# A change to a kernel

A Trainium2 kernel in Tile for eight cores. Each change is traced through the code before it is run; then its result is given, and at the end why.

## The inputs

From the reference program:

~~~python
kernel_name = 'mk_xattn_seq_d1_seqx_r2_03d48e'
~~~

The reference program's inputs, by name, type and shape, before any split over the cores:

~~~text
x: bfloat16 [4, 1024, 1024]
ctx_2048: bfloat16 [4, 1601, 1024]
mask_Bx1xSxS2_ff0: bfloat16 [4, 1, 1024, 1601]
L0_xattn_Wq: bfloat16 [1024, 1024]
L0_xattn_bq: bfloat16 [1024]
L0_xattn_Wk: bfloat16 [1024, 256]
L0_xattn_bk: bfloat16 [256]
L0_xattn_Wv: bfloat16 [1024, 256]
L0_xattn_bv: bfloat16 [256]
L0_xattn_Wo: bfloat16 [1024, 1024]
L0_xattn_bo: bfloat16 [1024]
L0_xattn_gamma: bfloat16 [1024]
L0_xattn_beta: bfloat16 [1024]
~~~

## The kernel

This version passes the check below.

~~~python
from contextlib import ExitStack
from concourse import bass, mybir
from concourse.libnrt import PhysicalAddress, logical_to_physical_core_id
from concourse.kernels.custom_comms.mesh import tile_mesh_allgather_device
from concourse.masks import make_identity
from concourse.replica_groups import get_dma_mask_from_physical
F32 = mybir.dt.float32
BF16 = mybir.dt.bfloat16
AF = mybir.ActivationFunctionType
ALU = mybir.AluOpType
P = 128
S = 1601
NS = 13
H = 1024
LB = 4
EPS = 1e-6
NARMS = 128
PB = 22
PB2 = 17
SCALE = 32 ** -0.5
RZ_LO, RZ_HI = 1e-30, 1e20
MASK_OFF, MASK_LO, MASK_HI = -300.0, -60.0, 20.0
def input_shard_spec():
    return {
        "x": (("core_a", "core_b"), "hbm", None),
        "ctx_2048": (("core_a", "core_b"), None, None),
        "mask_Bx1xSxS2_ff0": (("core_a", "core_b"), None, "hbm", None),
    }
def rows(s):
    return min(P, S - s * P)
def kernel(tc, ins, outs):
    nc = tc.nc
    x = ins["x"][0]
    ctx = ins["ctx_2048"][0]
    mask = ins["mask_Bx1xSxS2_ff0"][0, 0]
    wq, wk, wv, wo = (ins["L0_xattn_W" + c] for c in "qkvo")
    bq, bk, bv, bo = (ins["L0_xattn_b" + c] for c in "qkvo")
    gamma, beta = ins["L0_xattn_gamma"], ins["L0_xattn_beta"]
    out = outs[0]
    outer = ExitStack()
    es = ExitStack()
    with outer:
        const = outer.enter_context(tc.sbuf_pool(name="const", bufs=1))
        late = outer.enter_context(ExitStack())
        ec = es.enter_context
        outer.push(es)
        two = ec(tc.sbuf_pool(name="two", bufs=2))
        four = ec(tc.sbuf_pool(name="four", bufs=4))
        pp = ec(tc.sbuf_pool(name="pp", bufs=PB))
        ps_s = ec(tc.psum_pool(name="ps_s", bufs=3))
        ps_m = ec(tc.psum_pool(name="ps_m", bufs=1))
        x_sb = const.tile([P, LB, H], BF16, name="x_sb")
        wqp = const.tile([P, 2, 8, 4, P], BF16, name="wqp")
        wk_sb = const.tile([P, 8, 256], BF16, name="wk_sb")
        wv_sb = const.tile([P, 8, 256], BF16, name="wv_sb")
        brow = const.tile([10, P], BF16, name="brow")
        bvb = const.tile([P, 256], BF16, name="bvb")
        ctxT = const.tile([P, 8, NS * P], BF16, name="ctxT")
        KT = const.tile([P, 2, NS * P], BF16, name="KT")
        V = const.tile([P, NS + 1, 8, 34], BF16, name="V")
        vlast = const.tile([16, 2, 16, 34], BF16, name="vlast")
        klast = const.tile([P, 2, 64], BF16, name="klast")
        kpat = const.tile([P, 68], BF16, name="kpat")
        biasc = const.tile([P, 10], F32, name="biasc")
        mhalf = const.tile([P, 1], F32, name="mhalf")
        epst = const.tile([P, 1], F32, name="epst")
        rzall = const.tile([P, LB, 32], F32, name="rzall")
        mok = const.tile([P, 2, LB, 2], F32, name="mok")
        mcnt = const.tile([P, 3, LB, 2], F32, name="mcnt")
        ones = const.tile([P, 1], BF16, name="ones")
        okm = const.tile([P, 2 * LB * 32 + 4 * LB], F32, name="okm")
        flags = const.tile([1, 8, 16], F32, name="flags")
        ident = const.tile([P, P], BF16, name="ident")
        blocks = [(i * P, P) for i in range(LB)]
        NB = len(blocks)
        recv = [nc.dram_tensor(f"recv{i}", [8, n, H], BF16) for i, (_, n) in enumerate(blocks)]
        cc = ec(tc.collective(replica_groups=[list(range(8))], shared_outs=[r[:] for r in recv] + [flags[:]], sems=NB + 7))
        ec(tc.manual_schedule())
        early = ExitStack()
        outer.push(early)
        pp2 = early.enter_context(tc.sbuf_pool(name="pp2", bufs=PB2, side="right"))
        ps2 = ExitStack()
        outer.push(ps2)
        ps_x = [ps2.enter_context(tc.psum_pool(name="ps_x", bufs=1))]
        x_r = x.rearrange("(b p) h -> p b h", p=P)
        wq_r = wq[:, :].rearrange("(k p) n -> p k n", p=P)
        wk_r = wk[:, :].rearrange("(k p) n -> p k n", p=P)
        wv_r = wv[:, :].rearrange("(k p) n -> p k n", p=P)
        wo_r = wo[:, :].rearrange("(k p) n -> p k n", p=P)
        ld = nc.sync.dma_start
        ctx_nat = {}
        mask_nat = {}
        wq_st = {}
        def load_ctx(s):
            t = pp2.tile([P, H], BF16, name="q")
            ctx_nat[s] = t
            n = rows(s)
            ld(out=t[:n, :], in_=ctx[s * P : s * P + n, :])
        def load_mask(lb):
            t = two.tile([P, S], BF16, name="maskn")
            mask_nat[lb] = t
            ld(out=t[:], in_=mask[lb * P : (lb + 1) * P, :])
        def load_x(lb):
            ld(out=x_sb[:, lb, :], in_=x_r[:, lb, :])
        def load_wq(c, i):
            t = pp2.tile([P, H], BF16, name="q")
            wq_st[c, i] = t
            ld(out=t[:].rearrange("p (k n) -> p k n", k=2), in_=wq_r[:, 2 * i : 2 * i + 2, c * 512 : c * 512 + 512])
        def perm_wq(c, k, op):
            op(wqp[:, c, k].rearrange("p g (j d) -> p g j d", j=4), wq_st[c, k // 2][:, (k % 2) * 512 : (k % 2) * 512 + 512].rearrange("p (j g d) -> p g j d", j=4, g=4))
        ld(out=brow[0:4, :].rearrange("g (j d) -> g j d", j=4), in_=bq[0:512].rearrange("(j g d) -> g j d", j=4, g=4))
        ld(out=brow[4:8, :].rearrange("g (j d) -> g j d", j=4), in_=bq[512:1024].rearrange("(j g d) -> g j d", j=4, g=4))
        ld(out=brow[8:10, :], in_=bk[:].rearrange("(c n) -> c n", c=2))
        load_ctx(0)
        ld(out=wk_sb[:], in_=wk_r)
        load_x(0)
        for i in range(4):
            load_wq(0, i)
        load_ctx(1)
        load_mask(0)
        load_ctx(2)
        load_ctx(3)
        load_ctx(4)
        ld(out=bvb[:], in_=bv[None, :].to_broadcast([P, 256]))
        ld(out=wv_sb[:], in_=wv_r)
        for s in range(5, 9):
            load_ctx(s)
        load_x(1)
        for i in range(4):
            load_wq(1, i)
        warm = const.tile([P, 512], BF16, name="warm")[:]
        nc.vector.memset(warm, 0.0)
        make_identity(nc, ident[:])
        nc.vector.memset(V[:, :, :, 32:33], 1.0)
        nc.vector.memset(mhalf[:], -0.5)
        nc.vector.memset(ones[:], 1.0)
        nc.vector.memset(epst[:], EPS)
        nc.gpsimd.memset(kpat[:], 0.0)
        for j in range(4):
            nc.gpsimd.memset(kpat[32 * j : 32 * j + 32, :].rearrange("p (g w) -> p g w", w=17)[:, :, 4 * j : 4 * j + 1], 1.0)
        for c in range(2):
            nc.gpsimd.tensor_copy(vlast[:, c, :, 32:33], ident[:16, :16, None])
        xT = {}
        QT = {}
        emT = {}
        onat = {}
        flip = [0]
        now = [-1]
        def misc(shape, dt):
            flip[0] ^= 1
            pool = ps_x[0] if ps_x and flip[0] else ps_m
            return pool.tile(shape, dt, name="m")
        def chunks(n, cost, fn):
            return [(cost, lambda i=i: fn(i)) for i in range(n)]
        def warmup(n):
            t = ps_s.tile([P, 2, 512], F32, name="s")
            for i in range(n):
                nc.tensor.matmul(t[:, i % 2, :], warm[:, 0:P], warm, start=True, stop=True)
        def bias_item():
            t = misc([P, 10], BF16)
            nc.tensor.transpose(t[:], brow[:], ident[:10, :10])
            nc.vector.tensor_copy(biasc[:], t[:])
        def xt_item(lb, op=nc.vector.tensor_copy):
            def f(i):
                t = misc([P, 8, P], BF16)
                for k in range(8):
                    nc.tensor.transpose(t[:, k, :], x_sb[:, lb, k * P : (k + 1) * P], ident[:])
                xT[lb] = four.tile([P, 8, P], BF16, name="xT")
                op(xT[lb][:], t[:])
            return chunks(1, 1024, f)
        def ct_item(s, op=nc.vector.tensor_copy):
            def f(i):
                n = rows(s)
                t = misc([P, 8, P], BF16)
                src = ctx_nat.pop(s)
                for k in range(8):
                    nc.tensor.transpose(t[:, k, :n], src[:n, k * P : (k + 1) * P], ident[:n, :n])
                op(ctxT[:, :, s * P : s * P + n], t[:, :, :n])
            return chunks(1, 1024, f)
        def q_item(lb, c):
            st = {}
            def f(i):
                if i == 0:
                    st["t"] = misc([P, 4, P], F32)
                t = st["t"]
                for k in (2 * i, 2 * i + 1):
                    for g in range(4):
                        nc.tensor.matmul(t[:, g, :], wqp[:, c, k, g, :], xT[lb][:, k, :], start=(g == 0 and k == 0), stop=(g == 3 and k == 7))
                if i == 3:
                    q = two.tile([P, 4, P], BF16, name="QT", bufs=3)
                    QT[lb, c] = q
                    nc.vector.tensor_tensor(q[:], t[:], biasc[:, 4 * c : 4 * c + 4, None].to_broadcast([P, 4, P]), ALU.add)
            return chunks(4, 1024, f)
        def qg_item(lb, c, g):
            def f(i):
                t = misc([P, P], F32)
                for k in range(8):
                    nc.tensor.matmul(t[:], wqp[:, c, k, g, :], xT[lb][:, k, :], start=k == 0, stop=k == 7)
                if g == 0:
                    QT[lb, c] = two.tile([P, 4, P], BF16, name="QT", bufs=3)
                nc.vector.tensor_scalar(QT[lb, c][:, g, :], t[:], biasc[:, 4 * c + g : 4 * c + g + 1], None, ALU.add)
            return chunks(1, 1024, f)
        def k_item(ss, c):
            st = {}
            def f(i):
                if i == 0:
                    st["t"] = misc([P, 4, P], F32)
                t = st["t"]
                s = ss[i]
                n = rows(s)
                for k in range(8):
                    nc.tensor.matmul(t[:, i, :n], wk_sb[:, k, c * P : (c + 1) * P], ctxT[:, k, s * P : s * P + n], start=(i == 0 and k == 0), stop=(i == len(ss) - 1 and k == 7))
                if i == len(ss) - 1:
                    w = sum(rows(a) for a in ss)
                    nc.vector.tensor_scalar(KT[:, c, ss[0] * P : ss[0] * P + w], t[:].rearrange("p a b -> p (a b)")[:, 0:w], biasc[:, 8 + c : 9 + c], None, ALU.add)
                    if ss[-1] == NS - 1:
                        nc.vector.tensor_tensor(klast[:, c, :], kpat[:, 0:64], KT[:, c, S - 1 : S].to_broadcast([P, 64]), ALU.mult)
            return chunks(len(ss), 1024, f)
        v_done = {}
        def v_item(ss, c):
            st = {}
            def f(i):
                if i == 0:
                    st["t"] = misc([P, 4, P], F32)
                t = st["t"]
                s = ss[i]
                n = rows(s)
                for k in range(8):
                    nc.tensor.matmul(t[:n, i, :], ctxT[:, k, s * P : s * P + n], wv_sb[:, k, c * P : (c + 1) * P], start=(i == 0 and k == 0), stop=(i == len(ss) - 1 and k == 7))
                if i == len(ss) - 1:
                    m = len(ss)
                    nc.vector.tensor_tensor(
                        V[:n, ss[0] : ss[0] + m, 4 * c : 4 * c + 4, 0:32],
                        t[:n, 0:m, :].rearrange("p a (h d) -> p a h d", h=4),
                        bvb[:n, None, c * P : (c + 1) * P].to_broadcast([n, m, P]).rearrange("p a (h d) -> p a h d", h=4),
                        ALU.add,
                    )
                    v_done.update({(x, c): now[0] for x in ss if x != NS - 1})
            return chunks(len(ss), 1024, f)
        def vtail_item(c):
            def f(i):
                t = misc([P, 2, P], F32)
                c0 = c * P
                for k in range(8):
                    nc.tensor.matmul(t[64:128, 0, 0:64], ctxT[:, k, S - 65 : S - 1], wv_sb[:, k, c0 + 64 : c0 + 128], start=k == 0, stop=k == 7)
                for k in range(8):
                    nc.tensor.matmul(t[:16, 1, :], ctxT[:, k, S - 1 : S].to_broadcast([P, 16]), wv_sb[:, k, c0 : c0 + P], start=k == 0, stop=k == 7)
                nc.vector.tensor_tensor(
                    V[64:128, NS, 4 * c + 2 : 4 * c + 4, 0:32],
                    t[64:128, 0, 0:64].rearrange("p (h d) -> p h d", h=2),
                    bvb[64:128, c0 + 64 : c0 + 128].rearrange("p (h d) -> p h d", h=2),
                    ALU.add,
                )
                row = two.tile([16, P], BF16, name="vrow", bufs=1)
                nc.vector.tensor_tensor(row[:], t[:16, 1, :], bvb[:16, c0 : c0 + P], ALU.add)
                nc.vector.tensor_tensor(
                    vlast[:, c, :, 0:32].rearrange("p (j g) d -> p j g d", g=4),
                    row[:].rearrange("p (j d) -> p j d", j=4)[:, :, None, :].to_broadcast([16, 4, 4, 32]),
                    ident[:16, :16].rearrange("p (j g) -> p j g", g=4)[:, :, :, None].to_broadcast([16, 4, 4, 32]),
                    ALU.mult,
                )
                v_done[NS - 1, c] = now[0]
            return chunks(1, 1536, f)
        def m_item(lb, half):
            def f(i):
                if half == 0:
                    emT[lb] = four.tile([P, NS + 1, P], BF16, name="emT")
                t = misc([P, 8, P], BF16)
                mk = mask_nat[lb]
                for i in range(8 if half == 0 else 4):
                    s0 = (8 * half + i) * P
                    nc.tensor.transpose(t[:, i, :], mk[:, s0 : s0 + P], ident[:])
                if half == 1:
                    nc.tensor.transpose(t[0:64, 4, :], mk[:, S - 65 : S - 1], ident[:])
                    nc.tensor.transpose(t[64:128, 4, :], mk[:, S - 65 : S - 1], ident[:])
                    nc.tensor.transpose(t[:, 5, :], mk[:, S - 1 : S].to_broadcast([P, P]), ident[:])
                n = 8 if half == 0 else 6
                nc.scalar.activation(emT[lb][:, 8 * half : 8 * half + n, :], t[:, 0:n, :], AF.Exp)
            return chunks(1, 1024 if half == 0 else 896, f)
        def mask_range(lb, i):
            hf, kind = divmod(i, 3)
            m = mask_nat[lb][:, hf * 801 : min(S, hf * 801 + 801)]
            d = two.tile([P, 801], BF16, name="mscr", bufs=1)[:, 0 : min(801, S - hf * 801)]
            acc = mcnt[:, kind, lb, hf : hf + 1]
            if kind == 0:
                nc.vector.tensor_scalar(d, m, MASK_LO, 0.0, ALU.is_lt, ALU.add, accum_out=acc)
            elif kind == 1:
                nc.vector.tensor_scalar(d, m, MASK_OFF, 0.0, ALU.is_le, ALU.add, accum_out=acc)
            else:
                nc.vector.tensor_scalar(d, m, MASK_HI, 0.0, ALU.is_gt, ALU.add, accum_out=acc)
        def mask_ok():
            nc.vector.tensor_tensor(mok[:, 0], mcnt[:, 0], mcnt[:, 1], ALU.is_equal)
            nc.vector.tensor_scalar(mok[:, 1], mcnt[:, 2], 0.0, None, ALU.is_equal)
        phases = [(lb, c) for c in range(2) for lb in range(LB)]
        steps = [(ph, s) for ph in range(8) for s in range(NS)]
        NT = len(steps)
        first = [ph * NS for ph in range(8)]
        s_ps = {}
        p_sb = {}
        def scores(t, fill=0):
            ph, s = steps[t]
            lb, c = phases[ph]
            n = rows(s)
            tl = [ps_s.tile([P, 2, 512], F32, name="s") for _ in range(2)]
            for _ in range(fill):
                nc.tensor.matmul(tl[0][:, 0, :], ident[:], warm, start=True, stop=True)
            if s == NS - 1:
                for j in range(4):
                    r = slice(32 * j, 32 * j + 32)
                    o = slice(64 * (j // 2), 64 * (j // 2) + 64)
                    nc.tensor.matmul(tl[0][o, j % 2, :], KT[r, c, S - 65 : S - 1], QT[lb, c][r].rearrange("p g l -> p (g l)"), start=True, stop=True)
                for g in range(4):
                    nc.tensor.matmul(tl[1][:16, 0, 0:P], klast[:, c, 16 * g : 16 * g + 16], QT[lb, c][:, g, :], start=g == 0, stop=g == 3)
                s_ps[t] = tl
                return
            for j in range(4):
                r = slice(32 * j, 32 * j + 32)
                nc.tensor.matmul(tl[j // 2][:n, j % 2, :], KT[r, c, s * P : s * P + n], QT[lb, c][r].rearrange("p g l -> p (g l)"), start=True, stop=True)
            s_ps[t] = tl
        def expo(t, h):
            ph, s = steps[t]
            n = rows(s)
            pool = pp2 if (t < NS and h == 1) else pp
            p = pool.tile([P, 8, P], BF16, name="q" if pool is pp2 else "p")
            p_sb[t, h] = p
            if s == NS - 1:
                if h == 0:
                    nc.scalar.activation(p[:].rearrange("p a l -> p (a l)"), s_ps[t][0][:].rearrange("p a l -> p (a l)"), AF.Exp, scale=SCALE)
                else:
                    nc.scalar.activation(p[:16, 0, :], s_ps[t][1][:16, 0, 0:P], AF.Exp, scale=SCALE)
                return
            nc.scalar.activation(p[:n].rearrange("p a l -> p (a l)"), s_ps[t][h][:n].rearrange("p a l -> p (a l)"), AF.Exp, scale=SCALE)
        def on_pool(t, h):
            return h == 1 and t < NT - 6 and steps[t][1] != NS - 1 and (t < 13 or t % 2 == 1)
        def mult(t, h):
            ph, s = steps[t]
            lb = phases[ph][0]
            n = rows(s)
            p = p_sb[t, h]
            eng = nc.gpsimd if on_pool(t, h) else nc.vector
            if s == NS - 1:
                if h == 0:
                    eng.tensor_tensor(p[:], p[:], emT[lb][:, s, None, :].to_broadcast([P, 8, P]), ALU.mult)
                else:
                    eng.tensor_tensor(p[:16, 0, :], p[:16, 0, :], emT[lb][:16, NS, :], ALU.mult)
                return
            eng.tensor_tensor(p[:n], p[:n], emT[lb][:n, s, None, :].to_broadcast([n, 8, P]), ALU.mult)
        av_ps = {}
        av_done = {}
        def av_chunk(ph, h, t):
            lb, c = phases[ph]
            s = steps[t][1]
            n = rows(s)
            if s == 0:
                pool = ps_m if (ph, h) == (7, 1) else av_pool[0]
                av_ps[ph, h] = pool.tile([P, 8, 33], F32, name="m")
            a = av_ps[ph, h]
            if s == NS - 1:
                p = p_sb[t, 0]
                q = p_sb[t, 1]
                if h == 1:
                    p_sb.pop((t, 0))
                    p_sb.pop((t, 1))
                o = slice(64 * h, 64 * h + 64)
                for i in range(8):
                    nc.tensor.matmul(a[:, i, :], p[o, i, :], V[o, s + h, 4 * c + 2 * h + i // 4, 0:33], start=False, stop=False)
                nc.tensor.matmul(a[:], q[:16, 0, :], vlast[:, c, 8 * h : 8 * h + 8, 0:33], start=False, stop=True)
            else:
                p = p_sb.pop((t, h))
                for i in range(8):
                    nc.tensor.matmul(a[:, i, :], p[:n, i, :], V[:n, s, 4 * c + 2 * h + i // 4, 0:33], start=(s == 0 and i == 0), stop=False)
            if s == NS - 1:
                if lb not in onat:
                    onat[lb] = four.tile([P, 32, 32], BF16, name="onat")
                h0 = 16 * c + 8 * h
                rz = rzall[:, lb, h0 : h0 + 8, None]
                nc.vector.reciprocal(rz, a[:, :, 32:33])
                nc.vector.tensor_tensor(onat[lb][:, h0 : h0 + 8, :], a[:, :, 0:32], rz.to_broadcast([P, 8, 32]), ALU.mult)
                av_done[ph, h] = now[0]
        oT = {}
        yt = {}
        stt = {}
        L = {}
        def open_late():
            early.close()
            L["one"] = lp = late.enter_context(tc.sbuf_pool(name="late", bufs=1, side="right"))
            L["two"] = late.enter_context(tc.sbuf_pool(name="late2", bufs=2, side="right"))
            for nm, shape in (("wo", [P, 8, H]), ("bo", [P, H]), ("ga", [P, H]), ("be", [P, H])):
                L[nm] = lp.tile(shape, BF16, name="l_" + nm)
            ld(out=L["wo"][:], in_=wo_r)
            for nm, src in (("bo", bo), ("ga", gamma), ("be", beta)):
                ld(out=L[nm][:], in_=src[None, :].to_broadcast([P, H]))
        def ot_part(lb, k0, k1, t, op):
            if lb not in oT:
                oT[lb] = L["two"].tile([P, 8, P], BF16, name="oT", bufs=3)
            o = onat[lb][:].rearrange("p h d -> p (h d)")
            for k in range(k0, k1):
                nc.tensor.transpose(t[:, k - k0, :], o[:, k * P : (k + 1) * P], ident[:])
            op(oT[lb][:, k0:k1, :], t[:, 0 : k1 - k0, :])
        def ot_item(lb, k0, k1):
            return chunks(1, 128 * (k1 - k0), lambda i: ot_part(lb, k0, k1, misc([P, 8, P], BF16), nc.vector.tensor_copy))
        def xb_pre(lb):
            yt[lb] = two.tile([P, H], F32, name="yt", bufs=1)
            nc.gpsimd.tensor_tensor(yt[lb][:], x_sb[:, lb, :], L["bo"][:], ALU.add)
        def op_item(lb, hf):
            st = {}
            cs = slice(hf * 512, hf * 512 + 512)
            def f(i):
                if i == 0:
                    st["t"] = misc([P, 512], F32)
                t = st["t"]
                for k in (2 * i, 2 * i + 1):
                    nc.tensor.matmul(t[:], oT[lb][:, k, :], L["wo"][:, k, cs], start=k == 0, stop=k == 7)
                if i == 3:
                    if hf == 0:
                        stt[lb] = two.tile([P, 2, 6], F32, name="stt")
                    nc.vector.tensor_tensor(yt[lb][:, cs], t[:], yt[lb][:, cs], ALU.add)
                    nc.vector.bn_stats(stt[lb][:, hf, :], yt[lb][:, cs])
                    if hf == 1:
                        finish(lb)
            return chunks(4, 1024, f)
        yc = {}
        def pre_item(hf):
            lb = LB - 1
            st = {}
            cs = slice(hf * 512, hf * 512 + 512)
            def f(i):
                if i == 0:
                    st["t"] = misc([P, 512], F32)
                t = st["t"]
                if i == 0:
                    nc.tensor.matmul(t[:], ident[:], x_sb[:, lb, cs], start=True, stop=False)
                    nc.tensor.matmul(t[:], ident[:], L["bo"][:, cs], start=False, stop=False)
                else:
                    for k in (2 * i - 2, 2 * i - 1):
                        nc.tensor.matmul(t[:], oT[lb][:, k, :], L["wo"][:, k, cs], start=False, stop=k == 3)
                if i == 2:
                    if hf == 0:
                        yc["hi"] = L["one"].tile([P, H], BF16, name="ychi")
                        yc["lo"] = L["one"].tile([P, H], BF16, name="yclo")
                    nc.vector.tensor_copy(yc["hi"][:, cs], t[:])
                    nc.vector.tensor_tensor(yc["lo"][:, cs], t[:], yc["hi"][:, cs], ALU.subtract)
            return chunks(3, 1024, f)
        def yc_add(o, hf):
            cs = slice(hf * 512, hf * 512 + 512)
            nc.tensor.matmul(o, ident[:], yc["hi"][:, cs], start=True, stop=False)
            nc.tensor.matmul(o, ident[:], yc["lo"][:, cs], start=False, stop=False)
        def moments(lb):
            mv = two.tile([P, 2], F32, name="mv")
            nc.vector.bn_aggr(mv[:], stt[lb][:].rearrange("p a b -> p (a b)"))
            ve = two.tile([P, 1], F32, name="ve")
            nc.vector.tensor_scalar(ve[:], mv[:, 1:2], EPS, None, ALU.add)
            rs = two.tile([P, 1], F32, name="rs")
            nc.gpsimd.tensor_tensor(rs[:], ve[:], mhalf[:], ALU.pow)
            return mv, rs
        dveq = []
        def finish(lb):
            y = yt[lb]
            ob = L["two"].tile([P, H], BF16, name="ob")
            st = {}
            def mom():
                st["m"] = moments(lb)
            def center(cs):
                nc.vector.scalar_tensor_tensor(y[:, cs], y[:, cs], st["m"][0][:, 0:1], L["ga"][:, cs], ALU.subtract, ALU.mult)
            def shift(cs):
                nc.vector.scalar_tensor_tensor(ob[:, cs], y[:, cs], st["m"][1][:, 0:1], L["be"][:, cs], ALU.mult, ALU.add)
            dveq.append(mom)
            for f in (center, shift):
                for cs in (slice(0, 512), slice(512, 1024)):
                    dveq.append(lambda f=f, cs=cs: f(cs))
            dveq.append(lambda: gather(lb, ob))
            if lb < LB - 2:
                dveq.append(lambda: xb_pre(lb + 1))
        def gather(blk, ob):
            r0, n = blocks[blk]
            last = blk == NB - 1
            for arm in tc.SwitchCoreId([mybir.EngineType.Pool, mybir.EngineType.SP], n=NARMS):
                rank = arm.logical % 8
                first_id = arm.logical - rank
                phys = [logical_to_physical_core_id(first_id + r, arm.node_id_4, trn_type="TRN2") for r in range(8)]
                masks = [get_dma_mask_from_physical(phys[r], phys[0]) for r in range(8)]
                if rank == 0:
                    nc.sync.dma_start(out=out[0, r0 : r0 + n, :], in_=ob[:n])
                    if blk == 0:
                        cc.wait_entry_barrier(synchronizes=[recv[blk][:]])
                    if not last:
                        total = sum(bin(m).count("1") for m in masks[1:])
                        cc.wait_inc(cc.sems[blk], total, acquire=[recv[blk][:]])
                    for r in range(1, 8):
                        if last:
                            cc.wait_inc(cc.sems[blk + r - 1], bin(masks[r]).count("1"), acquire=[recv[blk][r]])
                        b = (r % 2) * 512 + r0
                        nc.sync.dma_start(out=out[r // 2, b : b + n, :], in_=recv[blk][r])
                else:
                    to = PhysicalAddress.from_phys(phys[0])
                    sem = cc.sems[blk + rank - 1 if last else blk]
                    cc.remote_dma(recv[blk][rank], ob[:n], remote_sem=sem, pid=to.pnc, routing_id=to.rid, dma_engine_mask=masks[rank])
        def true_max_path():
            with ExitStack() as fs:
                fe = fs.enter_context
                sb = fe(tc.sbuf_pool(name="f_sb", bufs=2))
                psa = fe(tc.psum_pool(name="f_psa", bufs=4))
                psb = fe(tc.psum_pool(name="f_psb", bufs=2))
                fe(tc.manual_schedule())
                mine = nc.dram_tensor("f_mine", [LB * P, H], BF16)
                every = nc.dram_tensor("f_every", [8 * LB * P, H], BF16)
                for lb in range(LB):
                    mk = sb.tile([P, S], BF16, name="mk")
                    nc.sync.dma_start(out=mk[:], in_=mask[lb * P : (lb + 1) * P, :])
                    t = psa.tile([P, 8, P], BF16, name="pa")
                    for k in range(8):
                        nc.tensor.transpose(t[:, k, :], x_sb[:, lb, k * P : (k + 1) * P], ident[:])
                    xt = sb.tile([P, 8, P], BF16, name="xt")
                    nc.vector.tensor_copy(xt[:], t[:])
                    on = sb.tile([P, 32, 32], BF16, name="on")
                    for c in range(2):
                        t = psa.tile([P, 4, P], F32, name="pa")
                        for g in range(4):
                            for k in range(8):
                                nc.tensor.matmul(t[:, g, :], wqp[:, c, k, g, :], xt[:, k, :], start=(g == 0 and k == 0), stop=(g == 3 and k == 7))
                        q = sb.tile([P, 4, P], BF16, name="q")
                        nc.vector.tensor_tensor(q[:], t[:], biasc[:, 4 * c : 4 * c + 4, None].to_broadcast([P, 4, P]), ALU.add)
                        for j in range(4):
                            for g in range(4):
                                r = slice(32 * j, 32 * j + 32)
                                sc = sb.tile([P, S], F32, name="sc")
                                for s0 in range(0, S, 512):
                                    n = min(512, S - s0)
                                    t = psa.tile([P, 512], F32, name="pa")
                                    nc.tensor.matmul(t[:, :n], q[r, g, :], KT[r, c, s0 : s0 + n], start=True, stop=True)
                                    nc.vector.scalar_tensor_tensor(sc[:, s0 : s0 + n], t[:, :n], SCALE, mk[:, s0 : s0 + n], ALU.mult, ALU.add)
                                top = sb.tile([P, 1], F32, name="top")
                                nc.vector.tensor_reduce(top[:], sc[:], mybir.AxisListType.X, ALU.max, negate=True)
                                pr = sb.tile([P, S], BF16, name="pr")
                                nc.scalar.activation(pr[:], sc[:], AF.Exp, bias=top[:])
                                pT = sb.tile([P, NS, P], BF16, name="pT")
                                for ss in (range(0, 8), range(8, NS)):
                                    t = psa.tile([P, 8, P], BF16, name="pa")
                                    for i, s in enumerate(ss):
                                        n = rows(s)
                                        nc.tensor.transpose(t[:n, i, :], pr[:, s * P : s * P + n], ident[:])
                                        nc.vector.tensor_copy(pT[:n, s, :], t[:n, i, :])
                                a = psb.tile([P, 33], F32, name="pb")
                                for s in range(NS):
                                    n = rows(s)
                                    nc.tensor.matmul(a[:], pT[:n, s, :], V[:n, s, 4 * c + j, 0:33], start=s == 0, stop=s == NS - 1)
                                rz = sb.tile([P, 1], F32, name="rz")
                                nc.vector.reciprocal(rz[:], a[:, 32:33])
                                nc.vector.tensor_scalar(on[:, 16 * c + 4 * j + g, :], a[:, 0:32], rz[:], None, ALU.mult)
                    t = psa.tile([P, 8, P], BF16, name="pa")
                    for k in range(8):
                        nc.tensor.transpose(t[:, k, :], on[:].rearrange("p h d -> p (h d)")[:, k * P : (k + 1) * P], ident[:])
                    ot = sb.tile([P, 8, P], BF16, name="ot")
                    nc.vector.tensor_copy(ot[:], t[:])
                    y = sb.tile([P, H], F32, name="y")
                    st = sb.tile([P, 2, 6], F32, name="st")
                    nc.vector.tensor_tensor(y[:], x_sb[:, lb, :], L["bo"][:], ALU.add)
                    for hf in range(2):
                        cs = slice(hf * 512, hf * 512 + 512)
                        t = psa.tile([P, 512], F32, name="pa")
                        for k in range(8):
                            nc.tensor.matmul(t[:], ot[:, k, :], L["wo"][:, k, cs], start=k == 0, stop=k == 7)
                        nc.vector.tensor_tensor(y[:, cs], t[:], y[:, cs], ALU.add)
                        nc.vector.bn_stats(st[:, hf, :], y[:, cs])
                    mv = sb.tile([P, 2], F32, name="mv")
                    nc.vector.bn_aggr(mv[:], st[:].rearrange("p a b -> p (a b)"))
                    rs = sb.tile([P, 1], F32, name="rs")
                    nc.vector.tensor_scalar(rs[:], mv[:, 1:2], EPS, None, ALU.add)
                    nc.gpsimd.tensor_tensor(rs[:], rs[:], mhalf[:], ALU.pow)
                    nc.vector.scalar_tensor_tensor(y[:], y[:], mv[:, 0:1], L["ga"][:], ALU.subtract, ALU.mult)
                    ob = sb.tile([P, H], BF16, name="ob")
                    nc.vector.scalar_tensor_tensor(ob[:], y[:], rs[:, 0:1], L["be"][:], ALU.mult, ALU.add)
                    nc.sync.dma_start(out=mine[lb * P : (lb + 1) * P, :], in_=ob[:])
                tile_mesh_allgather_device(tc, every[:], mine[:], replica_groups=[list(range(8))])
                nc.sync.dma_start(out=out[:, :, :].rearrange("b l h -> (b l) h"), in_=every[:])
        NZ = LB * 32
        fl = {}
        def check_z(c0, c1):
            z = rzall[:].rearrange("p a h -> p (a h)")[:, c0:c1]
            nc.gpsimd.tensor_scalar(okm[:, c0:c1], z, RZ_LO, None, ALU.is_ge)
            nc.gpsimd.tensor_scalar(okm[:, NZ + c0 : NZ + c1], z, RZ_HI, None, ALU.is_le)
        def check_early():
            check_z(0, NZ - 16)
            nc.gpsimd.tensor_copy(okm[:, 2 * NZ :], mok[:].rearrange("p a b c -> p (a b c)"))
        def check_last():
            check_z(NZ - 16, NZ)
            okr = okm[:, 0 : 2 * NZ].rearrange("p (a z) -> p a z", a=2)
            ok = const.tile([P, 2], F32, name="oke")
            fl["ok"] = ok
            nc.vector.tensor_reduce(ok[:, 0:1], okr[:, :, 0 : NZ - 16], mybir.AxisListType.XY, ALU.min)
            nc.vector.tensor_reduce(ok[:, 1:2], okm[:, 2 * NZ :], mybir.AxisListType.X, ALU.min)
            okr = okm[:, 0 : 2 * NZ].rearrange("p (a z) -> p a z", a=2)
            okl = const.tile([P, 1], F32, name="okl")
            nc.vector.tensor_reduce(okl[:], okr[:, :, NZ - 16 : NZ], mybir.AxisListType.XY, ALU.min)
            nc.vector.tensor_tensor(okl[:], okl[:], fl["ok"][:, 0:1], ALU.mult)
            okb = const.tile([P, 1], BF16, name="okb")
            nc.vector.tensor_tensor(okb[:], okl[:], fl["ok"][:, 1:2], ALU.mult)
            fl["okb"] = okb
        def send_flag():
            t = ps_m.tile([1, 1], F32, name="m")
            nc.tensor.matmul(t[:], fl["okb"][:], ones[:], start=True, stop=True)
            mine = const.tile([1, 16], F32, name="mine")
            nc.vector.tensor_copy(mine[:], t[:].to_broadcast([1, 16]))
            cc.remote_dma_broadcast_einops(flags[:], mine[:], remote_sem=cc.sems[NB + 6], repeat="R p f -> S p R f")
        def recv_flag():
            cc.wait_inc(cc.sems[NB + 6], 16, acquire=[flags[:]])
            low = const.tile([1, 1], F32, name="low")
            nc.vector.tensor_reduce(low[:], flags[:, :, 0], mybir.AxisListType.X, ALU.min)
            bad = const.tile([1, 1], mybir.dt.int32, name="bad")
            nc.vector.tensor_scalar(bad[:], low[:], float(P), None, ALU.is_lt)
            return bad
        def run(item):
            for _, f in item:
                f()
        warmup(10)
        bias_item()
        run(ct_item(0))
        run(k_item([0], 0))
        run(xt_item(0))
        for k in range(8):
            perm_wq(0, k, nc.vector.tensor_copy if k % 2 == 0 else nc.scalar.copy)
        run(q_item(0, 0))
        scores(0)
        work = []
        def add(e, d, item, ready=None):
            work.append([e, d, item, ready])
        for t in range(11):
            add(t, t + 1 if t < 4 else t, k_item([t + 2], 0))
            if t + 3 < NS:
                add(t, t + 1 if t < 4 else t, ct_item(t + 3))
            if t == 4:
                add(t, t + 1, xt_item(1))
            if t in (5, 6, 8, 9):
                add(t, t + 1, qg_item(1, 0, (5, 6, 8, 9).index(t)))
        made = {}
        def mark(key, item):
            c, f = item[-1]
            def g():
                f()
                made[key] = now[0]
            item[-1] = (c, g)
            return item
        def after(key, gap=2, also=None):
            return lambda: now[0] >= made.get(key, 999) + gap and (also is None or also())
        def done(ph):
            return lambda: av_done.get((ph, 1), 999) < now[0]
        quads = [(0, 1, 2, 3), (4, 5, 6, 7), (8, 9, 10, 11), (12,)]
        add(11, 12, m_item(1, 0))
        add(11, 13, m_item(1, 1))
        for ss in ((0, 1), (2, 3), (4, 5), (6, 7)):
            add(11, 99, v_item(ss, 0))
        add(13, 99, xt_item(2))
        for ss in ((8, 9), (10, 11), (12,)):
            add(11, 99, v_item(ss, 0))
        add(11, 99, vtail_item(0))
        add(17, 24, q_item(2, 0))
        add(21, 25, m_item(2, 0))
        add(21, 26, m_item(2, 1))
        add(23, 35, xt_item(3))
        add(26, 48, k_item(quads[0], 1))
        add(27, 37, q_item(3, 0))
        add(32, 38, m_item(3, 0))
        add(32, 39, m_item(3, 1))
        add(34, 50, q_item(0, 1))
        add(36, 53, k_item(quads[1], 1))
        add(39, 54, v_item(quads[0], 1))
        add(44, 57, k_item(quads[2], 1))
        add(47, 58, v_item(quads[1], 1))
        add(50, 61, k_item(quads[3], 1))
        add(52, 63, q_item(1, 1))
        add(54, 66, v_item(quads[2], 1))
        add(57, 68, v_item(quads[3], 1))
        add(57, 69, vtail_item(1))
        add(60, 76, q_item(2, 1))
        add(65, 999, mark("o0", ot_item(0, 0, 8)), done(4))
        add(65, 999, op_item(0, 0), after("o0"))
        add(65, 999, op_item(0, 1))
        add(70, 999, mark("o3", ot_item(3, 0, 4)))
        add(73, 89, q_item(3, 1))
        add(74, 999, pre_item(0))
        add(74, 999, pre_item(1))
        add(78, 999, mark("o1", ot_item(1, 0, 8)), done(5))
        add(78, 999, op_item(1, 0), after("o1"))
        add(78, 999, op_item(1, 1))
        add(91, 999, mark("o2", ot_item(2, 0, 8)), done(6))
        add(91, 999, op_item(2, 0), after("o2", 1, lambda: not dveq))
        add(91, 999, op_item(2, 1))
        av = [(ph, h, ph * NS + s) for ph in range(8) for h in range(2) for s in range(NS) if (ph, h) != (7, 1)]
        av7 = [(7, 1, 7 * NS + s) for s in range(NS)]
        side = {}
        def at(t, f, *a):
            side.setdefault(t, []).append((f, a))
        for s in range(9, NS):
            at(s - 8, load_ctx, s)
        at(4, load_mask, 1)
        for i in range(8):
            at(14 + i, perm_wq, 1, i, nc.vector.tensor_copy)
        at(12, load_x, 2)
        at(12, load_x, 3)
        at(18, load_mask, 2)
        at(28, load_mask, 3)
        for lb in range(LB):
            at(50 + 6 * lb, load_mask, lb)
            for i in range(6):
                at(54 + 6 * lb + i, mask_range, lb, i)
        at(78, mask_ok)
        at(NT - 4, check_early)
        at(63, xb_pre, 0)
        av_pool = []
        AV_START = 12
        def v_ok(a, t):
            return v_done.get((steps[a[2]][1], phases[a[0]][1]), 999) < t
        opening = [False]
        def av_ready(a, t):
            ph, h, ta = a
            lag = 4 if on_pool(ta, h) else 3 - (h == 0 and steps[ta][1] != NS - 1)
            if t >= NT - 6:
                lag = 2
            return t >= AV_START and ta + lag <= t and v_ok(a, t) and (ta != first[ph] or (ph, h) == (7, 1) or (opening[0] and max(av_done.values(), default=-1) < t))
        def run_av(t, n):
            used = 0
            while av and n > 0 and av_ready(av[0], t):
                if not av_pool:
                    ps2.close()
                    ps_x.clear()
                    av_pool.append(ec(tc.psum_pool(name="ps_a", bufs=1)))
                av_chunk(*av.pop(0))
                used += 264
                n -= 1
            while av7 and n > 0 and not work and av_ready(av7[0], t):
                av_chunk(*av7.pop(0))
                used += 264
                n -= 1
            return used
        def step_work(t, budget):
            now[0] = t
            for f, a in side.get(t, ()):
                f(*a)
            ended = 0
            for _ in range(2 if t >= first[7] else 1):
                if dveq:
                    dveq.pop(0)()
            backlog = len(p_sb)
            eager = t >= first[6] and (not work or not av or av[0][0] < 7)
            opening[0] = False
            left = budget - run_av(t, 7 if eager else 2 if backlog < 18 or t >= first[7] else 3 if backlog < 26 else 4)
            while work:
                e, d, item, ready = work[0]
                late_ = any(w[1] <= t for w in work)
                if not late_ and (e > t or left < 512 or (ready and not ready()) or ended >= (3 if ps_x else 1)):
                    break
                c, f = item.pop(0)
                f()
                left -= c
                if not item:
                    work.pop(0)
                    ended += 1
            opening[0] = True
            left -= run_av(t, max(2, int(left // 264)))
            return budget - left
        def p_room(t, h):
            cap = PB - 1
            while sum(1 for k in p_sb if not (k[0] < NS and k[1] == 1)) >= cap and not (t < NS and h == 1):
                if av and v_ok(av[0], 998):
                    if not av_pool:
                        run_av(t, 1)
                    else:
                        av_chunk(*av.pop(0))
                else:
                    run(work.pop(0)[2])
        now[0] = 0
        for f, a in side.pop(0, ()):
            f(*a)
        expo(0, 0)
        run(ct_item(1))
        expo(0, 1)
        run(m_item(0, 0))
        run(k_item([1], 0))
        scores(1)
        run(m_item(0, 1))
        run(ct_item(2))
        mult(0, 0)
        for t in range(1, NT):
            if t == 40:
                open_late()
            p_room(t, 0)
            expo(t, 0)
            mult(t - 1, 1)
            used = step_work(t, 1000 if t > NS and steps[t][1] == NS - 1 else 2200)
            if t + 1 < NT:
                scores(t + 1, max(0, -(-(1100 - used) // 512)) if steps[t][1] != NS - 1 else 0)
            p_room(t, 1)
            expo(t, 1)
            mult(t, 0)
        mult(NT - 1, 1)
        lb = LB - 1
        while work or dveq:
            while dveq:
                dveq.pop(0)()
            if work:
                run(work.pop(0)[2])
        sq = two.tile([P, 1], F32, name="sq")
        nc.scalar.activation(sq[:], epst[:], AF.Sqrt)
        both = ps_s.tile([P, 2, 512], F32, name="s")
        yp = [both[:, 0, :]]
        spare = both[:, 1, :]
        yc_add(yp[0], 0)
        def dummy(n):
            for _ in range(n):
                nc.tensor.matmul(spare, ident[:], x_sb[:, 0, 0:512], start=True, stop=True)
        dummy(2)
        while len(av) > 1:
            av_chunk(*av.pop(0))
        dummy(2)
        while av:
            av_chunk(*av.pop(0))
        yp.append(ps_s.tile([P, 2, 512], F32, name="s")[:, 0, :])
        yc_add(yp[1], 1)
        while len(av7) > 1:
            av_chunk(*av7.pop(0))
        stt[lb] = two.tile([P, 2, 6], F32, name="stt")
        fresh = ps_s.tile([P, 2, 8, P], BF16, name="s")
        for k0 in (4, 6):
            ot_part(lb, k0, k0 + 2, fresh[:, (k0 - 4) // 2], nc.scalar.copy)
            if av7:
                av_chunk(*av7.pop(0))
            for hf in range(2):
                for k in (k0, k0 + 1):
                    nc.tensor.matmul(yp[hf], oT[lb][:, k, :], L["wo"][:, k, hf * 512 : hf * 512 + 512], start=False, stop=k == 7)
                if k0 == 6:
                    nc.vector.bn_stats(stt[lb][:, hf, :], yp[hf])
        mv = two.tile([P, 2], F32, name="mv")
        nc.vector.bn_aggr(mv[:], stt[lb][:].rearrange("p a b -> p (a b)"))
        sd = two.tile([P, 1], F32, name="sd")
        nc.scalar.activation(sd[:], mv[:, 1:2], AF.Sqrt, bias=epst[:])
        rs = two.tile([P, 1], F32, name="rs")
        nc.vector.reciprocal(rs[:], sd[:])
        nm = two.tile([P, 1], F32, name="nm")
        nc.vector.scalar_tensor_tensor(nm[:], mv[:, 0:1], -1.0, rs[:], ALU.mult, ALU.mult)
        ob = L["two"].tile([P, H], BF16, name="ob")
        nn = L["two"].tile([P, H], BF16, name="oT", bufs=3)
        y = two.tile([P, H], F32, name="yt", bufs=1)
        A, B, C = slice(0, 512), slice(512, 768), slice(768, 1024)
        nc.scalar.activation(nn[:, C], yp[1][:, 256:512], AF.Identity, scale=rs[:, 0:1], bias=nm[:, 0:1])
        nc.scalar.activation(nn[:, B], yp[1][:, 0:256], AF.Identity, scale=rs[:, 0:1], bias=nm[:, 0:1])
        nc.gpsimd.tensor_tensor(nn[:, C], nn[:, C], L["ga"][:, C], ALU.mult)
        nc.gpsimd.tensor_tensor(ob[:, C], nn[:, C], L["be"][:, C], ALU.add)
        nc.vector.scalar_tensor_tensor(y[:, A], yp[0], mv[:, 0:1], L["ga"][:, A], ALU.subtract, ALU.mult)
        nc.vector.scalar_tensor_tensor(ob[:, A], y[:, A], rs[:, 0:1], L["be"][:, A], ALU.mult, ALU.add)
        nc.vector.tensor_tensor(nn[:, B], nn[:, B], L["ga"][:, B], ALU.mult)
        nc.vector.tensor_tensor(ob[:, B], nn[:, B], L["be"][:, B], ALU.add)
        check_last()
        gather(NB - 1, ob)
        send_flag()
        bad = recv_flag()
        es.close()
        unsafe = nc.values_load(bad[0:1, 0:1], min_val=0, max_val=1, skip_runtime_bounds_check_because="the comparison yields 0 or 1")
        with tc.If(unsafe != 0, preferred_fallthrough_block=False):
            true_max_path()
~~~

## The check

Each version is built for the chip and then run in the instruction-level simulator with its race detector on. The run must end, and the outputs must be finite and agree with the reference within bounds. A version can fail by a data race, a semaphore race, a deadlock, NaN or inf, wrong values, a read of memory that it has not written, or a refusal by the build. The simulator fills memory that was never written with NaN and refuses most reads of bytes that still belong to an earlier tile. Tile gives a tile its slot at its first write; tiles of one tag take their slots in the order in which the code first writes them, while other ready work may be reordered; a deadlock over slots is found when the kernel is built.

## Change 1, to the kernel above

~~~diff
--- before.py
+++ after.py
@@ -711,6 +711,7 @@
         def v_ok(a, t):
             return v_done.get((steps[a[2]][1], phases[a[0]][1]), 999) < t
         opening = [False]
+        partial = [False]
         def av_ready(a, t):
             ph, h, ta = a
             lag = 4 if on_pool(ta, h) else 3 - (h == 0 and steps[ta][1] != NS - 1)
@@ -721,15 +722,17 @@
             used = 0
             while av and n > 0 and av_ready(av[0], t):
                 if not av_pool:
+                    if partial[0]:
+                        return used
                     ps2.close()
                     ps_x.clear()
                     av_pool.append(ec(tc.psum_pool(name="ps_a", bufs=1)))
                 av_chunk(*av.pop(0))
-                used += 264
+                used += 400
                 n -= 1
             while av7 and n > 0 and not work and av_ready(av7[0], t):
                 av_chunk(*av7.pop(0))
-                used += 264
+                used += 400
                 n -= 1
             return used
         def step_work(t, budget):
@@ -743,7 +746,7 @@
             backlog = len(p_sb)
             eager = t >= first[6] and (not work or not av or av[0][0] < 7)
             opening[0] = False
-            left = budget - run_av(t, 7 if eager else 2 if backlog < 18 or t >= first[7] else 3 if backlog < 26 else 4)
+            left = budget - run_av(t, 5 if eager else 2 if backlog < 18 or t >= first[7] else 3 if backlog < 26 else 4)
             while work:
                 e, d, item, ready = work[0]
                 late_ = any(w[1] <= t for w in work)
@@ -752,22 +755,24 @@
                 c, f = item.pop(0)
                 f()
                 left -= c
+                partial[0] = bool(item)
                 if not item:
                     work.pop(0)
                     ended += 1
             opening[0] = True
-            left -= run_av(t, max(2, int(left // 264)))
+            left -= run_av(t, max(1, int(left // 400)))
             return budget - left
         def p_room(t, h):
             cap = PB - 1
             while sum(1 for k in p_sb if not (k[0] < NS and k[1] == 1)) >= cap and not (t < NS and h == 1):
-                if av and v_ok(av[0], 998):
+                if av and v_ok(av[0], 998) and (av_pool or not partial[0]):
                     if not av_pool:
                         run_av(t, 1)
                     else:
                         av_chunk(*av.pop(0))
                 else:
                     run(work.pop(0)[2])
+                    partial[0] = False
         now[0] = 0
         for f, a in side.pop(0, ()):
             f(*a)
@@ -786,9 +791,9 @@
             p_room(t, 0)
             expo(t, 0)
             mult(t - 1, 1)
-            used = step_work(t, 1000 if t > NS and steps[t][1] == NS - 1 else 2200)
+            used = step_work(t, 1200 if t > NS and steps[t][1] == NS - 1 else 2500)
             if t + 1 < NT:
-                scores(t + 1, max(0, -(-(1100 - used) // 512)) if steps[t][1] != NS - 1 else 0)
+                scores(t + 1, max(0, -(-(1300 - used) // 512)) if steps[t][1] != NS - 1 else 0)
             p_room(t, 1)
             expo(t, 1)
             mult(t, 0)
~~~

### Trace

1. Diff, in order.
- `partial = [False]`: a new Python flag, touching no memory.
- `run_av`: returns instead of closing `ps2` (the `ps_x` bank) while `partial[0]` is set; an AV chunk costs 400 instead of 264.
- `step_work`: eager count 7 to 5; `partial[0] = bool(item)`; trailing count `max(1, left // 400)`.
- `p_room`: the first AV opening also needs `not partial[0]`; a forced item clears the flag.
- Main loop: budgets 1200/2500, filler target 1300.
No shape, tag or semaphore changes; only emission order, the number of fillers and the pool that `misc` picks for some tiles do.

2. Early trips, t=1 to 10. Does the larger budget pull an item forward past its producer? At t=1, `k_item([2])` and `ct_item(3)` leave 2500-2048=452 < 512, so the loop breaks (it was 152 before). Trips 4 to 7 go negative on deadlines. t=10 takes `qg` and k12 and leaves 452, and `m_item(1,0)` has e=11. The order through t=10 is unchanged, so the KT, ctx and `pp2` order holds.

3. t=11: m(1,0) leaves 1476 and m(1,1) leaves 580. 580 ≥ 512, so the first chunk of `v_item((0,1),0)` now starts and its PSUM tile stays live across the step. That is new. t=12: it ends (`v_done`=12), and the (2,3) item's first chunk leaves 452, partial. t=13: `v_ok` holds since 12 < 13, but the flag is set and `run_av` returns. t=14: the same with (6,7). t=15: (6,7) ends, `xt_item(2)` runs whole and sets the flag False, left is 452, and the trailing count is 1: `ps2.close()` happens with no half-filled tile.
Could `ps_x` close under a live accumulation? No: `if partial[0]: return used` covers every route, and `p_room` has its own test.

4. Does `p` overflow while AV waits until 15? Non-`pp2` tiles before expo(15,0): h0 of 0..14 is 15, plus (13,1) and (14,1), giving 17, under the cap of 21. The `else: run(work.pop(0)[2])` branch is not reached.

5. t=16 to 23. t=16: backlog ≥ 26, so 4 chunks (s1..4), v(8,9) starts, then s5. t=17: s6 and s7, and v(8,9) ends; `ended >= 1` now breaks. t=18: s8, s9. t=19: s10, s11. t=20: vtail only. t=21: s12 closes (0,0). t=22: (0,1) opens with one chunk. At `p_room(23,0)` the count is (12,0) plus 20 = 21, so chunks are forced. The `pp2` chunks do not lower the count, so all of (0,1) runs through s=12, which pops (12,0).
Is anything read too early? Those probabilities were multiplied ten steps before, and `v_done` covers all of c=0. `ps_a` has one slot; its former readers (reciprocal, multiply) are already emitted. No cycle arises, as every slot waits only on earlier-emitted work.

6. `open_late()` at t=40 closes `pp2`. Are its h=1 tiles all read? Step 5 finishes (0,1) at the t=23 boundary, and `perm_wq(1, ·)` ends at t=21. Closed.

7. A middle trip with two AV chunks ready and two work chunks due: 2 AV (800), left 1700, two work chunks leave -348, then one AV. That is 3 per step against 2 produced. A group opens only in the trailing call one step after the previous end: 1+3+3+3+3 over about five steps, under the 6.5 a group may take. At a step with s=12 that runs two AV chunks first: 1200-800=400, so no work unless a deadline forces it. Deadlines (`late_`) force K, Q, V and masks regardless of budget, so producers of KT, QT and emT still precede use. QT has three buffers: QT(0,1), from t=34 on, takes the slot of QT(1,0), whose scores end with t=25. Holds.

8. Does `op_item(1,0)` reach `yt[1]` before `xb_pre(1)` sits in program order? Its ready test does not ask for an empty `dveq`. Let op(0,1) end at T; seven dveq entries then need up to T+7. FIFO work in between: o3 (T+1), q(3,1) two steps, pre0 two, pre1 two, o1 at T+8 at soonest, then a gap of 2. At most two 1024-chunks fit in 2500, as before. If t=89 forces o3 and q(3,1) into step T, then pre0 and pre1 take four steps, o1 follows at T+5 and op(1,0) at T+7, while dveq goes two per step from 91. `yt[1]` exists first. `op_item(2,0)` asks `not dveq`, and the drain loop empties dveq before each item.

9. The fixed-time reader: `at(NT - 4, check_early)` reads `rzall` columns 0 to 111 at t=100, so phases 0 to 6 must have written their reciprocals. Is slower AV still in time? From t=78 eager gives 5, left 500 < 512, then one more: 6 per step. A group is 1+6+6, three steps. At t=78 the cap of 21 tiles means phase 4 is finished or nearly so; (5,0) ends about 82 at worst, (5,1) about 85, and (6,0) catches up by 88, but its last chunk has ta=90 and lag 3, so t=93. (6,1) opens at 94 with at least 1, 95 brings 7, 96 brings 13. 96 < 100, three steps of slack. Its reciprocal is emitted before the check, so no unwritten read.

10. Forced chunks near the end: does `p_room` pop one whose multiply is not emitted? It stops at 20 tiles. With at most thirteen (7,1) tiles waiting, some eight older tiles remain, so the head is several steps old. If `av` were empty the count would be at most 14, under 21, so an empty `work.pop` is not met.

11. `av7` uses `ps_m` only when `not work`, and work never refills, so no misc tile competes. Last chunks (ta=102 and 103, lag 2) cannot run in the loop, so the tail still finds `av` and `av7` chunks. `oT` has three buffers: o0, o3, o1, then o2 in o0's slot and `nn` in o1's, both read out by then.

12. Fillers: now up to three into `tl[0][:, 0, :]` with start=True. Does leftover data leak into scores? The real matmul into that bank also has start=True; the Trainium skill's PSUM page says that flag's clear makes the write overwrite. TensorE matmuls run in program order by the same skill's TensorE page.

13. Weighing. The change alters only emission order, the number of fillers and the pool that `misc` picks for some tiles. The riskiest new situation is a V tile half filled when `ps_x` would close, closed by `if partial[0]: return used`. The next is `check_early`, met with three steps' margin. No fault remains; the forecast is a pass, with some risk from the hand count of late AV groups.

Verdict before the run: it passes the check (chance of passing: 90 in 100).

### Result

The version passed the check.

## Why change 1 passed

A near version deadlocked:

~~~text
concourse.bass_interp.DeadlockException: Deadlock detected!
Core 0, ins I-852, BassTilePoolBoundary (release boundary of pool ps_x) from kernel.py::724 deadlocked waiting for instruction I-910, InstTensorTensor from kernel.py::232 to complete in instruction I-852
Core 0, ins I-852, BassTilePoolBoundary (release boundary of pool ps_x) from kernel.py::724 deadlocked waiting for instruction I-902, InstMatmult from kernel.py::229 to complete in instruction I-852
Core 0, ins I-852, BassTilePoolBoundary (release boundary of pool ps_x) from kernel.py::724 deadlocked waiting for instruction I-903, InstMatmult from kernel.py::229 to complete in instruction I-852
[cut]
~~~

From that version to this one:

~~~diff
--- before.py
+++ after.py
@@ -712,4 +712,5 @@
             return v_done.get((steps[a[2]][1], phases[a[0]][1]), 999) < t
         opening = [False]
+        partial = [False]
         def av_ready(a, t):
             ph, h, ta = a
@@ -722,4 +723,6 @@
             while av and n > 0 and av_ready(av[0], t):
                 if not av_pool:
+                    if partial[0]:
+                        return used
                     ps2.close()
                     ps_x.clear()
@@ -753,4 +756,5 @@
                 f()
                 left -= c
+                partial[0] = bool(item)
                 if not item:
                     work.pop(0)
@@ -762,5 +766,5 @@
             cap = PB - 1
             while sum(1 for k in p_sb if not (k[0] < NS and k[1] == 1)) >= cap and not (t < NS and h == 1):
-                if av and v_ok(av[0], 998):
+                if av and v_ok(av[0], 998) and (av_pool or not partial[0]):
                     if not av_pool:
                         run_av(t, 1)
@@ -769,4 +773,5 @@
                 else:
                     run(work.pop(0)[2])
+                    partial[0] = False
         now[0] = 0
         for f, a in side.pop(0, ()):
~~~

The risky place is the first AV chunk, where `ps2.close()` gives up `ps_x` so that `ps_a` can be opened. The larger budget splits two-chunk V items across trips: trip 11 leaves 580 and starts `v_item((0, 1), 0)`, and each trip from 12 to 14 ends one item and starts the next.

Without the guard, AV first becomes ready in the trailing `run_av` of trip 13, just after the first chunk of (4,5). Counting `misc` calls makes that tile number 41. It is odd, so it lies in `ps_x`. Its second chunk is eight matmuls followed by the `tensor_tensor`. The message fits: the boundary I-852 waits for I-902, I-903 and I-910, and 902 to 909 is eight. The message's lines 229 and 232 are, counted in the printed kernel, `v_item`'s matmul and its `tensor_tensor`. The AV matmuls that need the new pool likely stand ahead of that chunk on TensorE's in-order queue, closing the cycle.

The deciding rule comes from the message: a pool's release waits for every access to its tiles, including those emitted later. Here `partial[0] = bool(item)` and `if partial[0]: return used` defer the close to trip 15, after `xt_item(2)` has ended whole. The original kernel was protected by arithmetic: 2200 - 2048 = 152 < 512, so each V item that ran before the close ended within its trip.

On a chip. No chip run of this version is shown, and a pass in the simulator leaves that open.

The trace in hindsight. The forecast was right. Step 3 decided it: it followed the half-filled tiles through trips 11 to 15 and closed on `if partial[0]: return used`. Its figures 1476, 580 and 452 recount correctly. It did not work out which pool the tile was in.

Step 12's "now up to three" presents as new what is old: 1100 and 1300 both round up to 3 fillers. Step 11's "nn in o1's" is a guess about slot choice. Steps 8 and 9 rest partly on estimated late trips; the pass settles, for this schedule in the simulator, that `yt[1]` and the `rzall` columns are written in time. Step 9's 93, 94 and 96 recount correctly.

To carry over. When a changed work budget lets a multi-chunk item straddle a trip in a manually scheduled kernel, check every pool close inside the loop for a tile whose later accesses have not yet been emitted, counting which pool holds it.
